# Reordering of the last attention steps across TensorE, VectorE and GpSimd: output-projection tiles, the final attend, and the low-half splits

A Trainium2 kernel in raw Bass, reviewed for correctness before it was run.

## The reference

~~~python
import numpy as np
import jax
import jax.numpy as jnp
def _softmax(x, axis=-1):
    return jax.nn.softmax(x, axis=axis)
def _gelu(x):
    return jax.nn.gelu(x, approximate=True)
def _silu(x):
    return jax.nn.silu(x)
def _sigmoid(x):
    return jax.nn.sigmoid(x)
def _layernorm(x, axis=-1, eps=1e-05):
    m = jnp.mean(x, axis=axis, keepdims=True)
    v = jnp.var(x, axis=axis, keepdims=True)
    return (x - m) / jnp.sqrt(v + eps)
def _scatter_add(tgt, idx, src, axis=0):
    return tgt.at[idx].add(src)
def _segment_sum(src, seg, n):
    return jax.ops.segment_sum(src, seg, n)
kernel_name = 'mk_sandwich_d1_jaxref_r8_c21502'
def setup_inputs(seed: int=0):
    np.random.seed(seed)
    _w = jnp.asarray
    def _L0_attn_setup():
        import jax, jax.numpy as jnp
        import numpy as np
        Q_DIM = 512
        N_HEADS = 32
        HEAD_DIM = 128
        INNER = N_HEADS * HEAD_DIM
        EPS = 1e-06
        def rms_norm(x, w):
            xf = x.astype(jnp.float32)
            var = jnp.mean(xf * xf, axis=-1, keepdims=True)
            return (w.astype(jnp.float32) * xf * jax.lax.rsqrt(var + EPS)).astype(x.dtype)
        key = jax.random.key(seed)
        ks = jax.random.split(key, 12)
        s = 1.0 / np.sqrt(Q_DIM)
        return {'hidden_states': jax.random.normal(ks[0], (2, 256, Q_DIM), dtype=jnp.float32), 'Wq': jax.random.normal(ks[1], (Q_DIM, INNER), dtype=jnp.float32) * s, 'bq': jnp.zeros((INNER,), dtype=jnp.float32), 'Wk': jax.random.normal(ks[2], (Q_DIM, INNER), dtype=jnp.float32) * s, 'bk': jnp.zeros((INNER,), dtype=jnp.float32), 'Wv': jax.random.normal(ks[3], (Q_DIM, INNER), dtype=jnp.float32) * s, 'bv': jnp.zeros((INNER,), dtype=jnp.float32), 'Wo': jax.random.normal(ks[4], (INNER, Q_DIM), dtype=jnp.float32) * s, 'bo': jnp.zeros((Q_DIM,), dtype=jnp.float32), 'gq': jnp.ones((INNER,), dtype=jnp.float32), 'gk': jnp.ones((INNER,), dtype=jnp.float32)}
    _L0_attn_in = _L0_attn_setup()
    def _L0_ffn_setup():
        import jax, jax.numpy as jnp
        import numpy as np
        MAX_THRESHOLD = 1.0 / 8.0
        SCALING = 32.0 / 16.0
        key = jax.random.key(seed)
        ks = jax.random.split(key, 8)
        B_, S, D, O, E, R = (4, 256, 512, 512, 8, 16)
        sd = 1.0 / np.sqrt(D)
        return {'x': jax.random.normal(ks[0], (B_, S, D), jnp.float32), 'W_base': jax.random.normal(ks[1], (O, D), jnp.float32) * sd, 'b_base': jax.random.normal(ks[2], (O,), jnp.float32) * 0.01, 'W_gate': jax.random.normal(ks[3], (E, D), jnp.float32) * sd, 'W_thr': jax.random.normal(ks[4], (1, D), jnp.float32) * sd, 'b_thr': jax.random.normal(ks[5], (1,), jnp.float32) * 0.01, 'A': jax.random.normal(ks[6], (E, R, D), jnp.float32) * sd, 'B': jax.random.normal(ks[7], (O,), jnp.float32)[None, :, None] * jnp.zeros((E, O, R), jnp.float32) + jax.random.normal(jax.random.fold_in(key, 7), (E, O, R), jnp.float32) * (1.0 / np.sqrt(R))}
    _L0_ffn_in = _L0_ffn_setup()
    _d = {'L0_attn_hidden_states': _L0_attn_in['hidden_states'], 'L0_attn_Wq': _L0_attn_in['Wq'], 'L0_attn_bq': _L0_attn_in['bq'], 'L0_attn_Wk': _L0_attn_in['Wk'], 'L0_attn_bk': _L0_attn_in['bk'], 'L0_attn_Wv': _L0_attn_in['Wv'], 'L0_attn_bv': _L0_attn_in['bv'], 'L0_attn_Wo': _L0_attn_in['Wo'], 'L0_attn_bo': _L0_attn_in['bo'], 'L0_attn_gq': _L0_attn_in['gq'], 'L0_attn_gk': _L0_attn_in['gk'], 'L0_ffn_W_base': _L0_ffn_in['W_base'], 'L0_ffn_b_base': _L0_ffn_in['b_base'], 'L0_ffn_W_gate': _L0_ffn_in['W_gate'], 'L0_ffn_W_thr': _L0_ffn_in['W_thr'], 'L0_ffn_b_thr': _L0_ffn_in['b_thr'], 'L0_ffn_A': _L0_ffn_in['A'], 'L0_ffn_B': _L0_ffn_in['B']}
    _x0 = _d['L0_attn_hidden_states']
    _d['L0_attn_hidden_states'] = jax.random.normal(jax.random.fold_in(jax.random.key(seed), 1), (2, 512, 512), dtype=_x0.dtype)
    del _x0
    return _d
def reference(L0_attn_hidden_states, L0_attn_Wq, L0_attn_bq, L0_attn_Wk, L0_attn_bk, L0_attn_Wv, L0_attn_bv, L0_attn_Wo, L0_attn_bo, L0_attn_gq, L0_attn_gk, L0_ffn_W_base, L0_ffn_b_base, L0_ffn_W_gate, L0_ffn_W_thr, L0_ffn_b_thr, L0_ffn_A, L0_ffn_B):
    def _L0_attn_ref(hidden_states, Wq, bq, Wk, bk, Wv, bv, Wo, bo, gq, gk):
        import jax, jax.numpy as jnp
        import numpy as np
        Q_DIM = 512
        N_HEADS = 32
        HEAD_DIM = 128
        INNER = N_HEADS * HEAD_DIM
        EPS = 1e-06
        def rms_norm(x, w):
            xf = x.astype(jnp.float32)
            var = jnp.mean(xf * xf, axis=-1, keepdims=True)
            return (w.astype(jnp.float32) * xf * jax.lax.rsqrt(var + EPS)).astype(x.dtype)
        B, S, _ = hidden_states.shape
        q = hidden_states @ Wq + bq
        k = hidden_states @ Wk + bk
        v = hidden_states @ Wv + bv
        q = rms_norm(q, gq)
        k = rms_norm(k, gk)
        q = q.reshape(B, S, N_HEADS, HEAD_DIM).transpose(0, 2, 1, 3)
        k = k.reshape(B, S, N_HEADS, HEAD_DIM).transpose(0, 2, 1, 3)
        v = v.reshape(B, S, N_HEADS, HEAD_DIM).transpose(0, 2, 1, 3)
        scale = 1.0 / np.sqrt(HEAD_DIM)
        attn = jnp.einsum('bhqd,bhkd->bhqk', q.astype(jnp.float32), k.astype(jnp.float32)) * scale
        attn = jax.nn.softmax(attn, axis=-1)
        out = jnp.einsum('bhqk,bhkd->bhqd', attn, v.astype(jnp.float32))
        out = out.transpose(0, 2, 1, 3).reshape(B, S, INNER).astype(hidden_states.dtype)
        return out @ Wo + bo
    def _L0_ffn_ref(x, W_base, b_base, W_gate, W_thr, b_thr, A, B):
        import jax, jax.numpy as jnp
        import numpy as np
        MAX_THRESHOLD = 1.0 / 8.0
        SCALING = 32.0 / 16.0
        base = jnp.einsum('bsd,od->bso', x, W_base) + b_base
        D = x.shape[-1]
        xf = x.reshape(-1, D)
        gate_logits = jax.nn.softmax(xf @ W_gate.T, axis=-1)
        thresholds = jax.nn.sigmoid(xf @ W_thr.T + b_thr) * MAX_THRESHOLD
        adapted = gate_logits - thresholds
        selected = (adapted >= 0).astype(x.dtype)
        weights = adapted * selected
        wsum = jnp.sum(weights, axis=-1, keepdims=True)
        wsum = jnp.where(wsum == 0, jnp.ones_like(wsum), wsum)
        weights = weights / wsum
        h = jnp.einsum('nd,erd->ner', xf, A)
        moe = jnp.einsum('ner,ne,eor->no', h, weights, B) * SCALING
        out = base + moe.reshape(base.shape)
        return out
    x = L0_attn_hidden_states
    x = x + _layernorm(_L0_attn_ref(_layernorm(x, axis=-1), L0_attn_Wq, L0_attn_bq, L0_attn_Wk, L0_attn_bk, L0_attn_Wv, L0_attn_bv, L0_attn_Wo, L0_attn_bo, L0_attn_gq, L0_attn_gk), axis=-1)
    x = x + _layernorm(_L0_ffn_ref(_layernorm(x, axis=-1), L0_ffn_W_base, L0_ffn_b_base, L0_ffn_W_gate, L0_ffn_W_thr, L0_ffn_b_thr, L0_ffn_A, L0_ffn_B), axis=-1)
    return x
_drawn_inputs = setup_inputs
def setup_inputs(seed=0):
    import zlib
    import numpy as np
    out = dict(_drawn_inputs(seed))
    spreads = {'L0_attn_bq': (0.0, 0.1),
     'L0_attn_bk': (0.0, 0.8),
     'L0_attn_bv': (0.0, 0.1),
     'L0_attn_bo': (0.0, 0.1),
     'L0_attn_gq': (1.0, 0.2),
     'L0_attn_gk': (1.0, 0.2)}
    factors = {'L0_ffn_b_base': 8.0}
    for name, (base, spread) in spreads.items():
        noise = np.random.default_rng([zlib.crc32(name.encode()), seed]).standard_normal(out[name].shape)
        drawn = base * np.exp(spread * noise) if base else spread * noise
        out[name] = jnp.asarray(drawn.astype(out[name].dtype))
    for name, factor in factors.items():
        out[name] = (out[name] * factor).astype(out[name].dtype)
    return out
~~~

## The kernel before

This version passed the check below.

Parts that the change does not touch are left out, as marked.

~~~python
from contextlib import ExitStack
import concourse.bass as bass
from concourse import mybir
F32 = mybir.dt.float32
F32R = mybir.dt.float32r
F16 = mybir.dt.float16
ALU = mybir.AluOpType
ACT = mybir.ActivationFunctionType
AX = mybir.AxisListType
P = 128
def build(nc, x, w_qk, w_vo, tables, bo, w_base, w_in, b_t, b_base, b_thr, out):
    NT = x.shape[0]
    D = x.shape[2]
    C = D // P
    HEADS = w_qk.shape[0]
    INNER = HEADS * P
    PAIRS = HEADS // 2
    TB = NT // 2
    S = TB * P
    TOK = NT * P
    E = 8
    R = P // E
    IN = P + E + 1
    WIDE = 2 * P
    LN_EPS, RMS_EPS = 1e-5, 1e-6
    SCORE_SCALE = float(P) ** -0.5
    assert C == TB == 4 and S == 512
    BY_BATCH = [(par, g) for b in range(2) for par in range(2) for g in (2 * b, 2 * b + 1)]
    vo_top_scratch = nc.dram_tensor("vo_top_scratch", [2, P], F32, kind="Internal").ap()
    qk_top_scratch = nc.dram_tensor("qk_top_scratch", [HEADS, P, 2], F32, kind="Internal").ap()
    q_k_scratch = nc.dram_tensor("q_k_scratch", [HEADS, 2, P, 2, S], F32, kind="Internal").ap()
    with ExitStack() as ctx:
        def sb(name, shape, dt=F32, stack=ctx):
            return stack.enter_context(nc.sbuf_tensor(name, shape, dt))
        def sem(name):
            return ctx.enter_context(nc.semaphore(name))
        ps = ctx.enter_context(nc.psum_tensor("ps", [P, 8, 512], F32))
        SCORE, YB, VB, OB = 0, 4, 6, 7
        X_UP, W_UP, QK_UP, P_UP = 2.0 ** 10, 2.0 ** 14, 2.0 ** 9, 2.0 ** 14
        V_DOWN = 2.0 ** 15 / (D * W_UP * X_UP)
        Q_DOWN = 2.0 ** 14 / (D * W_UP * X_UP)
        O_DOWN = 0.5 / P_UP
        B_UP = W_UP * X_UP * V_DOWN * 0.5 / W_UP
        LEAST = 1e-20
        X = (0, 1, 2, 3, 2, 3, 6, 7)
        SUMS = (5, 5, 7, 1)
        Z = ((4, 5, 6, 7), (7, 6, 7, 6))
        HIDDEN = (2, 2)
        BASE = ((0, 1, 4, 5), (7, 6, 0, 1))
        HW = (6, 4)
# ... lines 51 to 287 left out
        def _(sp):
# ... lines 289 to 316 left out
            def store_qk(h, par, b, count):
# ... lines 318 to 320 left out
                sp.dma_start(q_k_scratch[bass.ds(h, 1), b].rearrange("a p w n -> p (a w) n"),
                             qk_out[:, par, b]).then_inc(stored[par][b], 16)
            def phase_a(i, o, weights=True, tops=True, top=True, unit=3, more=None):
                h, par = 4 * i + o, o % 2
                if tops:
# ... lines 326 to 396 left out
            def load_wo(p):
                sp.wait_ge(wo_lo_ready, 2 * p + 2)
                sp.dma_start(wo_stage[:, :, :], w_vo[bass.ds(p + PAIRS + 1, 1)].rearrange(
                    "a p (h n) -> p (a h) n", h=2)).then_inc(wo_loaded, 16)
            def step(p, s, first=False, weights=True, more=True):
                n = 4 * p + s
                if more:
# ... lines 404 to 411 left out
                if not (first and s < 2):
                    sp.wait_ge(o_product, n - 1)
                    sp.sem_inc(turn_begun, 1)
                sp.dma_start_transpose(pair_k[:, s % 2, 0].rearrange("p i k q -> p (i k) q"),
                                       pair_q[:, 0].rearrange("p i k -> p (i k)")).then_inc(high_turned, 16)
                sp.wait_ge(low_ready, 4 * n + 4)
                sp.sem_inc(turn_begun, 1)
                sp.dma_start_transpose(pair_k[:, s % 2, 1].rearrange("p i k q -> p (i k) q"),
                                       pair_q[:, 1].rearrange("p i k -> p (i k)")).then_inc(low_turned, 16)
            for s in range(4):
                step(0, s, first=True)
# ... lines 423 to 462 left out
        def _(pool):
# ... lines 464 to 544 left out
            ADDED = 4 * HEADS + 4
# ... lines 546 to 560 left out
            def split_o(s, n):
# ... lines 562 to 567 left out
                pool.tensor_tensor(otl[:, sl, cols], o_t[:, sl, :], oth[:, sl, cols],
                                   ALU.subtract).then_inc(otl_ready, 1)
            def step(p, s, par, prepare=True, weights=True):
                n = 4 * p + s
                split_o((s - 2) % 4, n - 2)
                if prepare:
                    scale_k(p + s // 2, (s + 2) % 4)
                if weights:
                    if s == 0:
                        split_wo(p, par, 1, n - 2)
                    if s == 1:
                        split_wv(p + 1, 1 - par, 0, n - 2)
                    if s == 2:
                        split_wv(p + 1, 1 - par, 2, n - 2)
                    if s == 3:
                        split_wo(p + 1, 1 - par, 0, n - 2)
                if prepare:
                    low_k((s + 2) % 4, n + 2)
            split_o(0, 0)
            pool.wait_ge(rms_row_ready, 2)
            scale_k(0, 3)
            last_low_q(2)
            low_k(3, 3)
            scale_k(1, 0)
            split_o(1, 1)
            low_k(0, 4)
            scale_k(1, 1)
            split_wo(1, 1, 0, 1)
            low_k(1, 5)
            last_low_q(3)
            step(1, 0, 1)
            for s in range(1, 4):
                step(1, s, 1)
            with pool.Fori(1, PAIRS // 2 - 1) as i:
                for s in range(4):
                    step(2 * i, s, 0)
                for s in range(4):
                    step(2 * i + 1, s, 1)
            for s in range(4):
                step(PAIRS - 2, s, 0)
            step(PAIRS - 1, 0, 1)
            step(PAIRS - 1, 1, 1, weights=False)
            def low_base(c):
                pool.wait_ge(ffn_hi_ready, c + 1)
                pool.tensor_tensor(wb_lo[:, c, :], wb_stage[:, c, :], f32(wb_hi)[:, c, :],
                                   ALU.subtract).then_inc(ffn_lo_ready, 1)
            low_base(0)
            low_base(1)
            step(PAIRS - 1, 2, 1, prepare=False, weights=False)
            low_base(2)
            low_base(3)
            pool.wait_ge(ffn_hi_ready, C + 1)
            pool.tensor_tensor(bt_lo[:, :], bt_stage, f32(bt_hi[:, :]), ALU.subtract).then_inc(ffn_lo_ready, 1)
            step(PAIRS - 1, 3, 1, prepare=False, weights=False)
            pool.wait_ge(ffn_hi_ready, C + 2)
            pool.tensor_tensor(in_lo, in_stage, f32(in_hi), ALU.subtract).then_inc(ffn_lo_ready, 1)
            split_o(2, 4 * PAIRS - 2)
            def add_ffn(t):
                pool.wait_ge(y_shifted, t + 1)
                pool.wait_ge(ffn_normed, t + 1)
                pool.tensor_tensor(y[:, t, :], y[:, t, :], x_again(t), ALU.add).then_inc(out_ready[0], 1)
            ln_roots(1, 0, TB)
            ln_roots(2, 0, TB)
            ln_roots(1, TB, TB)
            ln_roots(2, TB, TB)
            ln_roots(3, 0, TB)
            pool.wait_ge(out_ready[1], 1)
            add_ffn(0)
            add_ffn(2)
            add_ffn(3)
            for t in range(TB, NT - 1):
                ln_roots(3, t, 1)
            add_ffn(TB)
            add_ffn(TB + 1)
            ln_roots(3, NT - 1, 1)
        @block.scalar
        def _(act):
            def high_wa(h, slot):
                act.wait_ge(qk_up_ready, h + 1)
                for w in range(2):
                    act.activation(wa_hi[:, slot, w], wa_stage[:, slot, w], ACT.Copy,
                                   scale=qk_up[:, slot, w:w + 1]).then_inc(wa_hi_ready, 1)
            def norm_x(*tiles):
                for t in tiles:
                    act.wait_ge(nmr_ready, t // 2 + 1)
                    act.activation(y[:, t, :], y[:, t, :], ACT.Identity, bias=nmr[:, 0, t:t + 1],
                                   scale=rstd[:, 0, t:t + 1]).then_inc(x_normed[0], 1)
            def high_x(b):
                for t in range(TB * b, TB * b + TB):
                    act.wait_ge(x_turned, t + 1)
                    act.activation(xh[:, :, t * P:(t + 1) * P],
                                   ps[:, X[t], :].rearrange("p (c n) -> p c n", c=C), ACT.Copy,
                                   scale=X_UP).then_inc(xh_ready, 1)
            norm_x(0)
            norm_x(2)
            high_x(0)
            high_wa(0, 0)
            high_wa(1, 1)
            norm_x(4)
            norm_x(6)
            high_x(1)
            act.wait_ge(tab_loaded, 16)
# ... lines 670 to 690 left out
            act.wait_ge(bias_ready, 2)
            for pos, (par, g) in enumerate(BY_BATCH):
                if pos == 0 or pos == 2:
                    act.wait_ge(q_b_ready, par + 1)
# ... lines 695 to 729 left out
            for pos, (par, g) in enumerate(BY_BATCH[0:6]):
# ... lines 731 to 737 left out
                item(par, g, 2 + par, 8 * (PAIRS - 1) + pos + 1)
            def evacuate_v(item, tile, bank):
                act.wait_ge(v_product, item)
                act.activation(vh[:, tile:tile + 2, :], ps[:, bank, :].rearrange("p (t n) -> p t n", t=2),
                               ACT.Copy, scale=V_DOWN).then_inc(vh_ready, 1)
            def high_k(s, m):
                act.wait_ge(qk_scaled, m + 1)
                act.activation(k_hi[:, s % 2, :], qk_in[:, s, 0, :], ACT.Copy).then_inc(qk_hi_ready, 1)
            def spread(b, bank):
                act.wait_ge(rms_spread, b + 1)
                act.activation(factors(b), ps[:, bank, :], ACT.Copy, scale=QK_UP).then_inc(rms_row_ready, 1)
            high_k(0, 0)
            spread(0, 4)
# ... lines 751 to 753 left out
            def evacuate_o(h, s, n):
                act.wait_ge(o_product, n + 1)
                act.sem_inc(o_begun, 1)
                act.activation(o_t[:, s % 2, :], ps[:, OB, :], ACT.Identity, bias=tab[:, 4, bass.ds(h, 1)],
                               scale=O_DOWN).then_inc(o_t_ready, 1)
            def last_high():
                act.wait_ge(o_product, 4 * PAIRS)
                act.activation(ps[:, VB, :], ps[:, VB, :], ACT.Identity, bias=tab[:, 4, HEADS - 1:HEADS],
                               scale=O_DOWN).then_inc(last_scaled, 1)
                act.wait_ge(last_scaled, 1)
                act.activation(oth[:, 1, S:2 * S], ps[:, VB, :], ACT.Copy).then_inc(last_high_ready, 1)
            def exponentials(n, sl, i):
                act.wait_ge(max_ready, 4 * n + i + 1)
                act.activation(ps[:, SCORE + i, :], ps[:, SCORE + i, :], ACT.Exp, bias=neg_max[:, sl, i:i + 1],
                               scale=-1.0, accum_out=row_sum[:, sl, i:i + 1]).then_inc(exp_ready, 1)
            def high_halves(n, sl, i, first=False):
                if i == 0:
                    act.wait_ge(inv_ready, n + 1)
                    if not first:
                        act.wait_ge(high_turned, 16 * n)
                act.activation(pair_q[:, 0, i, :], ps[:, SCORE + i, :], ACT.Identity,
                               scale=row_inv[:, sl, i:i + 1]).then_inc(high_ready, 1)
            def output(p, s):
                evacuate_o(2 * p + s % 2 - (0 if s >= 2 else 2), (s - 2) % 4, 4 * p + s - 2)
            def step(p, s, par, weights, value=True, prepare=True):
                n = 4 * p + s
                sl = s % 2
# ... lines 781 to 830 left out
            def wo_part(pair, slot, h, used):
                def one():
                    act.wait_ge(wo_loaded, 16 * pair + 16)
                    if used is not None:
                        act.sem_inc(o_begun, 1)
                        act.wait_ge(y_product, used)
                    split_wo(pair, slot, h)
                return one
# ... lines 839 to 904 left out
            LAST = 4 * PAIRS - 1
# ... lines 906 to 923 left out
        def _(pe):
# ... lines 925 to 928 left out
            pe.wait_ge(const_ready, 5)
            def in_between(bank, count):
                for _ in range(count):
                    pe.matmul(ps[:, bank, :], xh[:, 0, 0:P], xh[:, 0, 0:S], start=True, stop=True)
            def of_constants(bank, count):
                for _ in range(count):
                    pe.matmul(ps[:, bank, 0:2 * P], ident[:, :].bitcast(F16)[:, 0:P], ones[:, :].bitcast(F16),
# ... lines 936 to 949 left out
            def turn_x(b):
                for t in range(TB * b, TB * b + TB):
                    pe.wait_ge(x_normed[t % 2], t // 2 + 1)
                    for c in range(C):
                        ins = pe.transpose(ps[:, X[t], c * P:(c + 1) * P], y[:, t, c * P:(c + 1) * P], ident[:, :])
                    ins.then_inc(x_turned, 1)
            def q_or_k(par, g, slot):
                w, b = g % 2, g // 2
                cols = slice(b * S, (b + 1) * S)
                for c in range(C):
                    ins = three(ps[:, 4 * par + g, :], (wa_hi[:, slot, w, c], wa_lo[:, slot, w, c]),
                                (xh[:, c, cols], xl[:, c, cols]), c == 0, c == C - 1)
                ins.then_inc(qk_product, 1)
            of_constants(4, 24)
            turn_x(0)
# ... lines 965 to 999 left out
            with pe.Fori(1, PAIRS // 2) as i:
                for o in range(-2, 2):
                    phase_a(i, o)
            def v_item(slot, tile, bank):
                for k in range(2):
                    cols = slice((tile + k) * P, (tile + k + 1) * P)
                    for c in range(C):
                        ins = three(ps[:, bank, 2 * P * k:2 * P * (k + 1)], (xh[:, c, cols], xl[:, c, cols]),
                                    (wv_hi[:, slot, c], wv_lo[:, slot, c]), c == 0, c == C - 1)
                ins.then_inc(v_product, 1)
            def column_sums(b, bank):
                for w in range(2):
                    for t in range(TB):
                        col = NT * b + TB * w + t
                        tok = slice((TB * b + t) * P, (TB * b + t + 1) * P)
                        ins = pe.matmul(ps[:, bank, col:col + 1], acc[:, w, tok], ones[:, 0:1],
                                        start=True, stop=True)
                ins.then_inc(col_sums, 1)
            def spread(b, bank):
                pe.wait_ge(rms_ready, b + 1)
                for k in range(TB):
                    col = NT * b + TB + k
                    ins = pe.matmul(ps[:, bank, k * P:(k + 1) * P], rms[:, col:col + 1].broadcast_to([P, P]),
                                    ident[:, :], start=True, stop=True)
                ins.then_inc(rms_spread, 1)
            for pos, (par, g) in enumerate(BY_BATCH):
                if pos == 0 or pos == 2:
# ... lines 1027 to 1037 left out
            pe.wait_ge(var_ready, 5)
            def y_item(slot, tile, bank):
                cols = slice(tile * P, (tile + 1) * P)
                for h in range(2):
                    ins = three(ps[:, bank, :], (oth[:, h, cols], otl[:, h, cols]),
                                (wo_hi[:, slot, h, :], wo_lo[:, slot, h, :]), h == 0, h == 1)
                ins.then_inc(y_product, 1)
            def scores(n, s, first=False):
                sl = s % 2
                queries = pair(qk_in[:, s, 1, :])
                for i in range(TB):
                    if not first:
                        pe.wait_ge(low_ready, 4 * n - 3 + i)
                    rows = slice(i * P, (i + 1) * P)
                    three(ps[:, SCORE + i, :], (queries[:, 0, rows], queries[:, 1, rows]),
                          (k_hi[:, sl, :], k_lo[:, sl, :]), True, True).then_inc(scores_ready, 1)
            def attend(n, sl, b, bank=OB):
                pe.wait_ge(high_turned, 16 * n + 16)
                pe.wait_ge(low_turned, 16 * n + 16)
                d = slice(sl * P, (sl + 1) * P)
                for k in range(TB):
                    ins = three(ps[:, bank, :], (vh[:, TB * b + k, d], vl[:, TB * b + k, d]),
                                (pair_k[:, sl, 0, :, k, :], pair_k[:, sl, 1, :, k, :]), k == 0, k == TB - 1)
                ins.then_inc(o_product, 1)
            def rows(p, s, par, n, wait=True):
                pair, slot = (p, par) if s == 3 else (p - 1, 1 - par)
                pe.wait_ge(otl_ready, n - 1)
                pe.wait_ge(wo_lo_ready, 2 * pair + 2)
                for k in range(2):
                    if wait:
                        pe.wait_ge(y_added, 2 * n - 7 + k)
                    y_item(slot, 2 * ((s + 1) % 4) + k, YB + k)
            def values(p, s, par, n):
                pair, slot = (p + 1, 1 - par) if s == 3 else (p, par)
                pe.wait_ge(wv_lo_ready, 2 * pair + 2)
                pe.wait_ge(vl_ready, n + 1)
                v_item(slot, 2 * ((s + 1) % 4), VB)
            def step(p, s, par):
                n = 4 * p + s
# ... lines 1077 to 1079 left out
                rows(p, s, par, n)
                attend(n - 1, (s - 1) % 2, (s - 1) % 4 // 2)
            pe.wait_ge(qk_lo_ready, 1)
            scores(0, 0, first=True)
            q_or_k(1, 3, 3)
            pe.wait_ge(q_hi_ready, 2 * HEADS)
            pe.wait_ge(wv_lo_ready, 2)
            v_item(0, 0, VB)
            pe.wait_ge(qk_lo_ready, 2)
            scores(1, 1)
            pe.wait_ge(rms_row_ready, 1)
            v_item(0, 2, YB)
            pe.wait_ge(acc_ready, 4 * HEADS + 7)
            column_sums(1, YB + 1)
            pe.wait_ge(vl_ready, 1)
            v_item(0, 4, VB)
            pe.wait_ge(k_out_ready, 2 * HEADS)
            pe.wait_ge(vl_ready, 2)
            attend(0, 0, 0)
            spread(1, YB + 1)
            v_item(0, 6, YB)
            pe.wait_ge(qk_lo_ready, 3)
            scores(2, 2)
            pe.wait_ge(wv_lo_ready, 4)
            pe.wait_ge(vl_ready, 3)
            v_item(1, 0, VB)
            pe.wait_ge(otl_ready, 1)
            attend(1, 1, 0)
            pe.wait_ge(rms_row_ready, 2)
            pe.wait_ge(qk_lo_ready, 4)
            scores(3, 3)
            pe.wait_ge(vl_ready, 4)
            rows(0, 3, 0, 3, wait=False)
            attend(2, 0, 1)
            for s in range(4):
                step(1, s, 1)
            with pe.Fori(1, PAIRS // 2 - 1) as i:
                for s in range(4):
                    step(2 * i, s, 0)
                for s in range(4):
                    step(2 * i + 1, s, 1)
            for s in range(4):
                step(PAIRS - 2, s, 0)
            step(PAIRS - 1, 0, 1)
            step(PAIRS - 1, 1, 1)
            N = 4 * PAIRS - 2
            pe.wait_ge(qk_lo_ready, N + 1)
            scores(N, 2)
            values(PAIRS - 1, 2, 1, N)
            pe.wait_ge(otl_ready, N - 1)
            attend(N - 1, 1, 0)
            pe.wait_ge(qk_lo_ready, N + 2)
            scores(N + 1, 3)
            pe.wait_ge(y_added, 2 * N - 6)
            y_item(0, 6, YB)
            y_item(0, 7, YB + 1)
            pe.wait_ge(otl_ready, N)
            pe.wait_ge(wo_lo_ready, 2 * PAIRS)
            pe.wait_ge(vl_ready, N + 2)
            y_item(1, 0, VB)
            for k in range(2):
                pe.wait_ge(y_added, 2 * N - 5 + k)
                y_item(1, k + 1, YB + k)
            pe.wait_ge(low_ready, 4 * N + 5)
            y_item(1, 3, SCORE)
            attend(N, 0, 1)
            pe.wait_ge(y_added, 2 * N - 3)
            attend(N + 1, 1, 1, bank=VB)
            def last_rows(h):
                for t in range(TB):
                    cols = slice((TB + t) * P, (TB + t + 1) * P)
                    ins = three(ps[:, SCORE + t, :], (oth[:, h, cols], otl[:, h, cols]),
                                (wo_hi[:, 1, h, :], wo_lo[:, 1, h, :]), h == 0, h == 1)
                    if h == 1:
                        ins.then_inc(y_product, 1)
            pe.wait_ge(otl_ready, N + 1)
            pe.wait_ge(y_added, 2 * N)
            last_rows(0)
            pe.wait_ge(last_low_ready, 1)
            last_rows(1)
            in_between(OB, 8)
            def turn_z(b, tiles):
                for k in tiles:
                    pe.wait_ge(z_ready[k % 2], 2 * b + k // 2 + 1)
                    for c in range(C):
                        ins = pe.transpose(ps[:, Z[b][k], c * P:(c + 1) * P],
                                           z[:, k, c * P:(c + 1) * P], ident[:, :])
                    ins.then_inc(z_turned, 1)
            def hidden(b, tiles):
                for k in tiles:
                    t = TB * b + k
                    pe.wait_ge(zl_ready, t + 1)
                    cols = slice(t * P, (t + 1) * P)
                    half = slice(WIDE * (k % 2), WIDE * (k % 2 + 1))
                    for c in range(C):
                        rhs = slice(c * IN, c * IN + WIDE)
                        ins = three(ps[:, HIDDEN[b] + k // 2, half], (zh[:, c, cols], zl[:, c, cols]),
                                    (in_hi[:, rhs], in_lo[:, rhs]), c == 0, c == C - 1)
                    if k == TB - 1:
                        ins.then_inc(hidden_ready, 1)
            def base(b, k, parts=range(C)):
                cols = slice((TB * b + k) * P, (TB * b + k + 1) * P)
                for c in parts:
                    three(ps[:, BASE[b][k], :], (zh[:, c, cols], zl[:, c, cols]),
                          (wb_hi[:, c, :], wb_lo[:, c, :]), c == 0, False)
            def turn_hw(b):
                pe.wait_ge(hw_ready, b + 1)
                for k in range(TB):
                    ins = pe.transpose(ps[:, HW[b], k * P:(k + 1) * P], hw[:, b, k * P:(k + 1) * P], ident[:, :])
                ins.then_inc(hw_turned, 1)
            def experts(b, k):
                pe.wait_ge(hw_lo_ready, b + 1)
                cols = slice(k * P, (k + 1) * P)
                three(ps[:, BASE[b][k], :], (hw_hi[:, b, cols], hw_lo[:, b, cols]), (bt_hi[:, :], bt_lo[:, :]),
                      False, True).then_inc(ffn_product, 1)
            turn_z(0, range(TB))
            pe.wait_ge(ffn_lo_ready, 2 + C)
            pe.wait_ge(y_added, 2 * N + 2)
            hidden(0, range(TB))
            pe.wait_ge(y_added, 2 * N + TB)
            for k in range(TB):
                base(0, k)
            turn_hw(0)
            turn_z(1, (0,))
            pe.wait_ge(hw_lo_ready, 1)
            turn_z(1, (1,))
# ... lines 1206 to 1224 left out
        def _(dve):
            links, measured, roots = [0], [0], [0]
            def link(ins):
                links[0] += 1
                ins.then_inc(chain, 1)
                dve.wait_ge(chain, links[0])
            def y_tile(t):
                return y[:, t, :]
            def tile_stats(src, stage, t):
                dve.bn_stats(stats[:, stage, t, :], src(t)).then_inc(stats_ready, 1)
            def tile_moments(stage, t):
# ... lines 1236 to 1238 left out
            def moments(src, stage, tiles, before=None):
                for j, t in enumerate(tiles):
                    if before:
                        before(t)
                    tile_stats(src, stage, t)
                    if j:
                        tile_moments(stage, tiles[j - 1])
# ... lines 1246 to 1254 left out
            def offsets(stage, t, k):
                tiles = slice(t, t + k)
                wait_roots()
                dve.scalar_tensor_tensor(out=nmr[:, stage, tiles], in0=mv[:, stage, tiles, 0], scalar=-1.0,
                                         in1=rstd[:, stage, tiles], op0=ALU.mult,
                                         op1=ALU.mult).then_inc(nmr_ready, 1)
            def largest_qk(h, par, slot, count, first=False):
                dve.wait_ge(wa_loaded[slot], count)
                dve.tensor_reduce(qk_top[:, par, :], wa_stage[:, slot].rearrange("p w c n -> p w (c n)"), AX.X,
# ... lines 1264 to 1351 left out
            def x_moments(t):
                moments(y_tile, 0, (t, t + 1), before=lambda t: dve.wait_ge(x_loaded[t], 16))
                variances(0, t, 2)
            def largest_of_first(w):
# ... lines 1356 to 1490 left out
            phase_a(PAIRS // 2 - 1, 1, top=False)
            def mean_squares(b, bank):
                cols = slice(NT * b, NT * b + NT)
                dve.wait_ge(col_sums, b + 1)
# ... lines 1495 to 1522 left out
            scores_down(1, 1, 1, 0)
            def first_keys(b, bank):
                dve.wait_ge(rms_spread, b + 1)
                dve.wait_ge(qk_loaded[2 * b], 16)
# ... lines 1527 to 1536 left out
            out_factors()
            def split_v(item, tile, bank):
                dve.wait_ge(vh_ready, item)
                dve.scalar_tensor_tensor(out=vl[:, tile:tile + 2, :],
                                         in0=ps[:, bank, :].rearrange("p (t n) -> p t n", t=2),
                                         scalar=V_DOWN, in1=vh[:, tile:tile + 2, :], op0=ALU.mult,
                                         op1=ALU.subtract).then_inc(vl_ready, 1)
            def add_y(count, tile, bank, to=None):
                dve.wait_ge(y_product, count)
                to = tile if to is None else to
                return dve.scalar_tensor_tensor(out=y[:, tile, :], in0=ps[:, bank, :], scalar=y_down[:, :],
# ... lines 1548 to 1559 left out
            def inverses(n, sl):
# ... lines 1561 to 1563 left out
                dve.tensor_scalar(row_inv[:, sl, :], row_rec[:, sl, :], P_UP, None,
                                  ALU.mult).then_inc(inv_ready, 1)
            def low_halves(n, sl, i, first=False):
                dve.wait_ge(high_ready, 4 * n + i + 1)
                if i == 0 and not first:
                    dve.wait_ge(low_turned, 16 * n)
                dve.scalar_tensor_tensor(out=pair_q[:, 1, i, :], in0=ps[:, SCORE + i, :],
                                         scalar=row_inv[:, sl, i:i + 1],
                                         in1=pair_q[:, 0, i, :], op0=ALU.mult,
                                         op1=ALU.subtract).then_inc(low_ready, 1)
            def add_rows(s, n, to=None):
                for k in range(2):
                    add_y(2 * n - 5 + k, 2 * ((s + 1) % 4) + k, YB + k, to).then_inc(y_added, 1)
            def step(p, s, par, value=True, rows=True, down=True, to=None):
                n = 4 * p + s
# ... lines 1579 to 1614 left out
            inverses(2, 0)
            split_v(4, 6, YB)
            for i in range(TB):
                low_halves(2, 0, i)
            scores_down(3, 1, 1, 1)
            step(0, 3, 0, rows=False)
            dve.wait_ge(y_down_ready, 1)
            dve.wait_ge(y_set, 16)
# ... lines 1623 to 1659 left out
                dve.wait_ge(hidden_ready, b + 1)
                if b == 0:
                    dve.wait_ge(thr_loaded, 16)
                link(dve.tensor_reduce(g_s[:, 2, gb], both(b)[:, :, P:P + E], AX.X, ALU.max))
                dve.tensor_tensor(g_e[:, gb, :], both(b)[:, :, P:P + E], over_experts(b, 2),
                                  ALU.subtract).then_inc(gate_in, 1)
                dve.tensor_scalar(g_s[:, 0, gb], both(b)[:, :, P + E], thr_bias[:, 0:1], None,
                                  ALU.add).then_inc(gate_in, 1)
            def gates(b):
                gb = slice(TB * b, TB * b + TB)
                dve.wait_ge(gate_exp, 2 * b + 2)
                dve.tensor_scalar(g_s[:, 5, gb], g_s[:, 1, gb], 8.0, 8.0, ALU.mult, ALU.add)
                link(dve.tensor_reduce(g_s[:, 3, gb], g_e[:, gb, :], AX.X, ALU.add))
                dve.reciprocal(g_s[:, 6, gb], g_s[:, 5, gb])
                link(dve.reciprocal(g_s[:, 4, gb], g_s[:, 3, gb]))
                link(dve.tensor_tensor(g_p[:, gb, :], g_e[:, gb, :], over_experts(b, 4), ALU.mult))
                link(dve.tensor_tensor(g_w[:, gb, :], g_p[:, gb, :], over_experts(b, 6), ALU.subtract))
                link(dve.tensor_scalar(g_p[:, gb, :], g_w[:, gb, :], 0.0, 2.0, ALU.max, ALU.mult))
                link(dve.tensor_reduce(g_s[:, 7, gb], g_p[:, gb, :], AX.X, ALU.add))
                link(dve.tensor_scalar(g_s[:, 8, gb], g_s[:, 7, gb], 0.0, None, ALU.is_equal))
                link(dve.scalar_tensor_tensor(out=g_s[:, 9, gb], in0=g_s[:, 7, gb], scalar=0.5,
                                              in1=g_s[:, 8, gb], op0=ALU.mult, op1=ALU.add))
                link(dve.reciprocal(g_s[:, 7, gb], g_s[:, 9, gb]))
                link(dve.tensor_tensor(g_w[:, gb, :], g_p[:, gb, :], over_experts(b, 7), ALU.mult))
                dve.tensor_tensor(hw[:, b, :].rearrange("p (t e r) -> p t e r", e=E, r=R),
                                  both(b)[:, :, 0:P].rearrange("p t (e r) -> p t e r", r=R),
                                  g_w[:, gb, :].unsqueeze(3).broadcast_to([P, TB, E, R]),
                                  ALU.mult).then_inc(hw_ready, 1)
            def low_hw(b):
                dve.wait_ge(hw_hi_ready, b + 1)
                dve.tensor_tensor(hw_lo[:, b, :], ps[:, HW[b], :], f32(hw_hi[:, b, :]),
                                  ALU.subtract).then_inc(hw_lo_ready, 1)
            def add_bias(t):
                dve.wait_ge(ffn_product, t + 1)
                return dve.tensor_tensor(x_again(t), ps[:, BASE[t // TB][t % TB], :], bb, ALU.add)
            def add_ffn(t):
                dve.wait_ge(y_shifted, t + 1)
                dve.wait_ge(ffn_normed, t + 1)
                dve.tensor_tensor(y[:, t, :], y[:, t, :], x_again(t), ALU.add).then_inc(out_ready[1], 1)
            N = 4 * PAIRS - 2
            step(PAIRS - 1, 2, 1)
            maxima(N + 1, 1)
            added = 2 * N - 6
            add_y(added + 1, 6, YB).then_inc(y_added, 1)
            inverses(N + 1, 1)
            add_y(added + 2, 7, YB + 1).then_inc(y_added, 1)
            for i in range(TB):
                low_halves(N + 1, 1, i)
            added += 2
            for t, bank in enumerate((VB, YB, YB + 1, SCORE)):
                add_y(added + t + 1, t, bank).then_inc(y_added, 1)
                if t:
                    dve.wait_ge(y_added, added + t)
                    tile_stats(y_tile, 1, t - 1)
            added += TB
            dve.wait_ge(y_added, added)
            tile_stats(y_tile, 1, TB - 1)
            for t in range(TB):
                tile_moments(1, t)
            variances(1, 0, TB)
            offsets(1, 0, TB)
            moments(y_tile, 2, (0, 1), before=add_x)
            last_low()
            moments(y_tile, 2, (2, 3), before=add_x)
            variances(2, 0, TB)
            for t in (TB + 2, TB + 3):
                add_y(added + t - TB + 1, t, SCORE + t - TB).then_inc(y_added, 1)
            offsets(2, 0, TB)
            make_z(0)
            for t in (TB, TB + 1):
                add_y(added + t - TB + 1, t, SCORE + t - TB).then_inc(y_added, 1)
            dve.wait_ge(y_added, added + TB)
            moments(y_tile, 1, range(TB, NT), before=lambda t: low_z(t - TB, 0))
            variances(1, TB, TB)
            offsets(1, TB, TB)
            gate_arguments(0)
            moments(y_tile, 2, range(TB, NT), before=add_x)
            variances(2, TB, TB)
            gates(0)
            offsets(2, TB, TB)
            make_z(1)
            low_hw(0)
            low_z(0, 1)
            dve.wait_ge(bb_loaded, 16)
            for t in range(TB):
                if t == 1:
                    low_z(1, 1)
                add_bias(t).then_inc(ffn_read, 1)
            low_z(2, 1)
            dve.wait_ge(ffn_read, TB)
            moments(x_again, 3, range(TB), before=lambda t: low_z(3, 1) if t == 2 else None)
            variances(3, 0, TB)
            gate_arguments(1)
            offsets(3, 0, TB)
            gates(1)
            add_ffn(1)
            low_hw(1)
            for t in range(TB, NT):
                link(add_bias(t))
                moments(x_again, 3, (t,))
                variances(3, t, 1)
                if t > TB:
                    offsets(3, t - 1, 1)
            t = NT - 1
            link(dve.tensor_scalar(x_again(t), x_again(t), mv[:, 3, t, 0:1], None, ALU.subtract))
            add_ffn(t - 1)
# ... lines 1766 to 1769 left out
def kernel(L0_attn_hidden_states, L0_attn_Wq, L0_attn_bq, L0_attn_Wk, L0_attn_bk, L0_attn_Wv, L0_attn_bv,
# ... lines 1771 to 1776 left out
    D, C = x.shape[-1], x.shape[-1] // P
# ... lines 1778 to 1804 left out
    }
    nc = bacc.Bacc("TRN2", target_bir_lowering=False, num_devices=1)
    arrays = {name: np.ascontiguousarray(a) for name, a in arrays.items()}
    aps = [nc.dram_tensor(name, a.shape, mybir.dt.from_np(a.dtype), kind="ExternalInput").ap()
           for name, a in arrays.items()]
    out = nc.dram_tensor("out", arrays["x"].shape, F32, kind="ExternalOutput").ap()
# ... lines 1811 to 1814 left out
~~~

## The change

The change shortens the hand-over from attention to the feed-forward layer. The previous pair's tile 7 projection is held back so that TensorE can produce the last pair's tiles 0 to 3 sooner. The last attend is unrolled so that its products with the high half of the probabilities start before the low half has been transposed. VectorE follows the new tile order and adds tile 7 once the first layer-norm variances are under way. GpSimd splits the earlier head output sooner and holds the last one until the delayed tile has been read, and the filler matmuls go.

~~~diff
--- before.py
+++ after.py
@@ -615,13 +615,14 @@
             low_base(1)
             step(PAIRS - 1, 2, 1, prepare=False, weights=False)
             low_base(2)
             low_base(3)
+            step(PAIRS - 1, 3, 1, prepare=False, weights=False)
             pool.wait_ge(ffn_hi_ready, C + 1)
             pool.tensor_tensor(bt_lo[:, :], bt_stage, f32(bt_hi[:, :]), ALU.subtract).then_inc(ffn_lo_ready, 1)
-            step(PAIRS - 1, 3, 1, prepare=False, weights=False)
             pool.wait_ge(ffn_hi_ready, C + 2)
             pool.tensor_tensor(in_lo, in_stage, f32(in_hi), ALU.subtract).then_inc(ffn_lo_ready, 1)
+            pool.wait_ge(y_product, 8 * PAIRS - 4)
             split_o(2, 4 * PAIRS - 2)
             def add_ffn(t):
                 pool.wait_ge(y_shifted, t + 1)
                 pool.wait_ge(ffn_normed, t + 1)
@@ -1131,34 +1132,42 @@
             pe.wait_ge(qk_lo_ready, N + 2)
             scores(N + 1, 3)
             pe.wait_ge(y_added, 2 * N - 6)
             y_item(0, 6, YB)
-            y_item(0, 7, YB + 1)
             pe.wait_ge(otl_ready, N)
             pe.wait_ge(wo_lo_ready, 2 * PAIRS)
             pe.wait_ge(vl_ready, N + 2)
             y_item(1, 0, VB)
-            for k in range(2):
-                pe.wait_ge(y_added, 2 * N - 5 + k)
-                y_item(1, k + 1, YB + k)
+            y_item(1, 1, YB + 1)
+            pe.wait_ge(y_added, 2 * N - 5)
+            y_item(1, 2, YB)
             pe.wait_ge(low_ready, 4 * N + 5)
             y_item(1, 3, SCORE)
             attend(N, 0, 1)
             pe.wait_ge(y_added, 2 * N - 3)
-            attend(N + 1, 1, 1, bank=VB)
+            y_item(0, 7, YB + 1)
+            pe.wait_ge(high_turned, 16 * N + 32)
+            for k in range(TB):
+                for v in (vh, vl):
+                    pe.matmul(ps[:, VB, :], v[:, TB + k, P:2 * P], pair_k[:, 1, 0, :, k, :],
+                              start=k == 0 and v is vh, stop=False)
+            pe.wait_ge(low_turned, 16 * N + 32)
+            for k in range(TB):
+                ins = pe.matmul(ps[:, VB, :], vh[:, TB + k, P:2 * P], pair_k[:, 1, 1, :, k, :],
+                                start=False, stop=k == TB - 1)
+            ins.then_inc(o_product, 1)
             def last_rows(h):
                 for t in range(TB):
                     cols = slice((TB + t) * P, (TB + t + 1) * P)
                     ins = three(ps[:, SCORE + t, :], (oth[:, h, cols], otl[:, h, cols]),
                                 (wo_hi[:, 1, h, :], wo_lo[:, 1, h, :]), h == 0, h == 1)
                     if h == 1:
                         ins.then_inc(y_product, 1)
             pe.wait_ge(otl_ready, N + 1)
-            pe.wait_ge(y_added, 2 * N)
+            pe.wait_ge(y_added, 2 * N - 1)
             last_rows(0)
             pe.wait_ge(last_low_ready, 1)
             last_rows(1)
-            in_between(OB, 8)
             def turn_z(b, tiles):
                 for k in tiles:
                     pe.wait_ge(z_ready[k % 2], 2 * b + k // 2 + 1)
                     for c in range(C):
@@ -1701,23 +1710,24 @@
             maxima(N + 1, 1)
             added = 2 * N - 6
             add_y(added + 1, 6, YB).then_inc(y_added, 1)
             inverses(N + 1, 1)
-            add_y(added + 2, 7, YB + 1).then_inc(y_added, 1)
+            add_y(added + 2, 0, VB).then_inc(y_added, 1)
             for i in range(TB):
                 low_halves(N + 1, 1, i)
-            added += 2
-            for t, bank in enumerate((VB, YB, YB + 1, SCORE)):
+            added += 1
+            for t, bank in ((1, YB + 1), (2, YB), (3, SCORE)):
                 add_y(added + t + 1, t, bank).then_inc(y_added, 1)
-                if t:
-                    dve.wait_ge(y_added, added + t)
-                    tile_stats(y_tile, 1, t - 1)
+                dve.wait_ge(y_added, added + t)
+                tile_stats(y_tile, 1, t - 1)
             added += TB
             dve.wait_ge(y_added, added)
             tile_stats(y_tile, 1, TB - 1)
             for t in range(TB):
                 tile_moments(1, t)
             variances(1, 0, TB)
+            added += 1
+            add_y(added, 7, YB + 1).then_inc(y_added, 1)
             offsets(1, 0, TB)
             moments(y_tile, 2, (0, 1), before=add_x)
             last_low()
             moments(y_tile, 2, (2, 3), before=add_x)
~~~

## The check

The check is the build for the chip, then a run in the instruction-level simulator with its race detector on. The run must end, and the outputs must be finite and agree with the reference within bounds. The ways it can end:

A. it passes
B. a data race: two accesses to the same memory (SBUF, PSUM or DRAM) that nothing orders, a PSUM bank conflict among them
C. a semaphore race: a wait that different increments can meet, or an increment or clear that is not ordered with a wait and can change what the wait sees
D. deadlock or hang: instructions wait on each other for ever, whether the build finds the cycle, the simulator stops, or the run times out
E. NaN or inf turns up in an output or on the way
F. wrong values: finite, but they differ from the reference by more than the check allows
G. a read of memory that was never written or still holds another tile's data, or an access out of bounds
H. the build refuses the kernel: no space, an operand or instruction that the hardware rules do not allow, or a check of the builder such as low-precision accumulation
I. the chip stops the program with an error

## The review, before the run

With 32 heads, PAIRS = 16 and N = 62. `rows` runs for n = 3 to 61, so `y_product` is 118 on entry to the tail.

**Counts of y_product.** TensorE now issues tile 6 (119), `y_item(1, 0, VB)` (120), `y_item(1, 1, YB + 1)` (121), `y_item(1, 2, YB)` (122), `y_item(1, 3, SCORE)` (123) and `y_item(0, 7, YB + 1)` (124). `last_rows` gives 125 to 128. VectorE takes 119 for tile 6 and 120 for tile 0 from VB. With `added` = 119 the loop takes 121, 122 and 123 from YB+1, YB and SCORE. Then 124 is tile 7 from YB+1. Every count names the right tile and bank. `added` ends at 124 as before, so the unchanged waits at 126 and 128 keep their meaning.

**Bank reuse.**
- YB+1 for tile 1: its old content was read by count 118, and `2 * N - 6` is 118.
- YB for tile 2: the wait `2 * N - 5` = 119 is tile 6's add.
- YB+1 for tile 7 and VB for the last attend: `2 * N - 3` = 121 covers both the add from VB (120) and the add from YB+1 (121).
- SCORE for `last_rows`: `2 * N - 1` = 123 is the add of tile 3. The other SCORE banks are covered through `low_turned`.
- Bank 5 in `turn_z(0, ...)`: TensorE no longer waits directly for add 124 first. The `z_ready` chain starts from VectorE's later `offsets(2, 0, TB)`, after add 124 in that queue. In-order completion on VectorE is already relied on in `gates`, where an unlinked write of `g_s[:, 5, gb]` is read after a later link.

**oth and otl.** Tile 7 of pair 14 is now read after `attend(N, 0, 1)`. The old ordering through `o_product` therefore no longer protects batch 1, head 0 from `split_o(2, 4 * PAIRS - 2)`. The new `pool.wait_ge(y_product, 8 * PAIRS - 4)` waits for 124, exactly that tile. Head 1 is written by `last_high` after `o_product` 64, which follows tile 7 in TensorE order.

**The unrolled attend.** It issues vh·high, vl·high and vh·low over the same slices as `attend(N + 1, 1, 1)`. There is one `start`, one `stop` on the last matmul, and one `o_product` increment. `16 * N + 32` = 1024 is the full count of both transposes. Only the accumulation order changes.

**Deadlock.** VectorE's `add_y(added + 2, 0, VB)` now stands before `low_halves(N + 1, 1, i)`.
- That add needs `y_item(1, 0, VB)`, hence `otl_ready` 62, hence `split_o(1, 61)`, ScalarE's evacuation of output 61 and `low_base(3)`.
- Output 61 needs `o_product` 62, which precedes this tail. `inverses(N + 1, 1)` is already issued, so `high_halves` of step 63 can run.
- Moving the last GpSimd step ahead of `bt_lo` removes one dependency from this path.
- A cycle could come from a hidden load for `low_base` standing behind the last low transpose. The pairing of those splits with steps 61 and 62 makes that unlikely.
- GpSimd's wait for 124 needs only adds up to 121, and TensorE needs `split_o(62)` only afterwards.

**Same-engine dependencies.** Waits at 120, 121, 122 and 123 precede the statistics of tiles 0 to 3. The two adds into y tile 7 have many completed waits between them.

**Filler matmuls.** `in_between(OB, 8)` signalled nothing, so its removal takes away no increment.

**Least trust.** `wo_hi` and `wo_lo` slot 0 are now read until `y_product` 124 instead of 120. If an omitted feed-forward buffer reuses that storage behind a wait for 120, it would race. No visible line does so: the last projection split is pair 15 in slot 1, and the feed-forward low splits name other buffers.

Chances: A 0.82, B 0.08, C 0.01, D 0.05, E 0.005, F 0.015, G 0.005, H 0.01, I 0.005.

Forecast: A

## The result

The version passed the check. It also gave the right result on a Trainium2 chip.

## An earlier try

An earlier version of this change failed with a data race:

~~~text
RaceCondition: Single-core race (core 0)
WRITE(oth) without proper synchronization with prior op READ(oth) which is PE instruction #5435, but this WRITE is only synchronized with PE instructions through #5433.
Prior Instruction I-5201 :  PE Matmult out=[dt.float32@ps_set+2560:[[4096, 128], [1, 512]]] in=[dt.float16@wo_lo_set:[[2048, 128], [1, 512]], dt.float16@oth_set+896:[[2048, 128], [1, 128]]] start_tensor_calc=False stop_tensor_calc=False tile_size=(128, 128) tile_position=(0, 0) 
Current Instruction I-1412 :  PL TensorCopy out=[dt.float16@oth_set+512:[[2048, 128], [1, 512]]] in=[dt.float32@o_t_set:[[1024, 128], [1, 512]]]  update:S[oth_ready]++1
~~~

From that version to this one:

~~~diff
--- before.py
+++ after.py
@@ -615,18 +615,19 @@
             low_base(1)
             step(PAIRS - 1, 2, 1, prepare=False, weights=False)
             low_base(2)
             low_base(3)
             step(PAIRS - 1, 3, 1, prepare=False, weights=False)
             pool.wait_ge(ffn_hi_ready, C + 1)
             pool.tensor_tensor(bt_lo[:, :], bt_stage, f32(bt_hi[:, :]), ALU.subtract).then_inc(ffn_lo_ready, 1)
             pool.wait_ge(ffn_hi_ready, C + 2)
             pool.tensor_tensor(in_lo, in_stage, f32(in_hi), ALU.subtract).then_inc(ffn_lo_ready, 1)
+            pool.wait_ge(y_product, 8 * PAIRS - 4)
             split_o(2, 4 * PAIRS - 2)
             def add_ffn(t):
                 pool.wait_ge(y_shifted, t + 1)
                 pool.wait_ge(ffn_normed, t + 1)
                 pool.tensor_tensor(y[:, t, :], y[:, t, :], x_again(t), ALU.add).then_inc(out_ready[0], 1)
             ln_roots(1, 0, TB)
             ln_roots(2, 0, TB)
             ln_roots(1, TB, TB)
             ln_roots(2, TB, TB)
~~~

## Which parts matter

Each of these was run through the same check:

- the change without its part at lines 1140 to 1147 (from `for k in range(2):`) of the kernel before: failed with a data race ("PsumBankConflict: PSUM bank conflict (core 0): DVE READ(ps) and the earlier PE WRITE(ps) both use PSUM bank 5, partitions 0-31, and nothing orders them: the earlier instruction is PE instruction #5415 and engine DVE is only synchronized with PE instructions through #5409. Two engines may not access one 2048-byte PSUM bank within the same 32-partition quadrant at the same time, reads included and whether or not their bytes overlap (here partitions 0-127 on PE and 0-127 on DVE): the bank is one single-ported RAM per partition and the hardware does not arbi")
- the change without its part at lines 1156 to 1156 (from `pe.wait_ge(y_added, 2 * N)`) of the kernel before: passed the check
- the change without its part at lines 1705 to 1720 (from `add_y(added + 2, 7, YB + 1).then_inc(y_added, 1)`) of the kernel before: failed with a data race ("PsumBankConflict: PSUM bank conflict (core 0): DVE READ(ps) and the earlier PE WRITE(ps) both use PSUM bank 5, partitions 0-31, and nothing orders them: the earlier instruction is PE instruction #5406 and engine DVE is only synchronized with PE instructions through #5403. Two engines may not access one 2048-byte PSUM bank within the same 32-partition quadrant at the same time, reads included and whether or not their bytes overlap (here partitions 0-127 on PE and 0-127 on DVE): the bank is one single-ported RAM per partition and the hardware does not arbi")

## Why

PAIRS is 16 and N is 62, so `y_product` is 118 when the tail begins. The change keeps four hand-overs right.

**`oth`, batch 1, head 0.** `split_o(2, 4 * PAIRS - 2)` overwrites columns 512 to 1023 of head 0 in `oth` and `otl`. The delayed `y_item(0, 7, YB + 1)` reads columns 896 to 1023 there. In the kernel before, tile 7 came ahead of `attend(N, 0, 1)`, so GpSimd was safe through `o_product` 63 and `evacuate_o`. After the move that chain ends one step too early.

The earlier try shows this. GpSimd was synchronised only through #5433, and the read was #5435. If `three` issues three matmuls, a projection tile is six and an attend twelve. Counting on from #5403 as the end of tile 0 puts tiles 1, 2 and 3 at #5409, #5415 and #5421, and the attend at #5433. #5435 is then the second matmul of tile 7, and its operands `wo_lo_set` and `oth_set+896` agree.

The fix is `pool.wait_ge(y_product, 8 * PAIRS - 4)`, which is 124, tile 7's own count. A wait for 123 would pass at tile 3 (not run).

**`oth`, head 1.** Tile 7 also reads head 1, which `last_high` writes after `o_product` 64. Tile 7 stands before the last attend, so that count covers it. Placed after the attend, it would lose that order (not run).

**PSUM banks against counts.** `y_product` carries no tile name, so each add on VectorE must wait for at least the count that its own tile has in TensorE's order. TensorE gives 119 to 124 for tiles 6, 0, 1, 2, 3 and 7, in YB, VB, YB+1, YB, SCORE and YB+1. VectorE consumes them in that order. Two runs show what a mismatch does:
- With the old VectorE order, count 120 was taken for bank 5 while TensorE could still be writing tile 1 there. VectorE was ordered only through #5403 and the conflict was with #5406.
- With the old TensorE block, in which tile 7 was then not issued at all, tile 2 went to YB+1 as count 122, but VectorE read bank 5 at 121. The conflict was #5415 against #5409.

**Bank reuse.** `pe.wait_ge(y_added, 2 * N - 3)` is 121. It covers the add from VB (120) and tile 1's add from YB+1 (121), so the last attend and tile 7 may write there. `pe.wait_ge(y_added, 2 * N - 1)` is 123, tile 3's add from SCORE, which `last_rows` overwrites. Keeping the old wait for 124 also passed, so the relaxation is not needed for correctness.

Bank 5 is written again by `turn_z`. Before it stand `pe.wait_ge(last_low_ready, 1)` and the `z_ready` waits, both fed by work later in VectorE's queue than add 124.

**No cycle.** GpSimd's wait for 124 stands before its last `split_o`. On the way to tile 7 TensorE's visible waits reach no further than `otl_ready` 62 and `y_added` 121 on those two counters, and it needs that last split (`otl_ready` 63) afterwards.

**The unrolled attend.** If `three` forms high·high, high·low and low·high, the same twelve products go into VB under one `start`, with one `o_product` increment. The waits for 1024 are the full counts of both transposes.

**Not settled.** No run isolates the unrolling, the earlier GpSimd step or the removed `in_between(OB, 8)`. The bodies of `three`, `split_o`, `last_low` and `make_z` are partly or wholly left out, so their places in these chains are inferred. Nothing shown measures speed.

## On a chip

The version also gave the right result on a Trainium2 chip, as the result states. Same-engine VectorE dependencies deserve a check of their own: the Trainium skill's page "VectorE: DVE Perf Modes" says that the pipeline drain does not by itself make a same-engine read after a write safe, and nothing shown says how far the race detector covers this. How far one chip run covers other timings is settled by nothing shown.

## The review in hindsight

The forecast was right, and the deciding step was the one on `oth`: "The old ordering through `o_product` therefore no longer protects batch 1, head 0". That is the race of the earlier try. The review closed it with the right line and number, 124. It also matched every `y_product` count with tile and bank on both engines, which is what the two failing partial runs break.

One point could have been tighter. For bank 5 before `turn_z`, it relied on the `z_ready` chain. TensorE's own `pe.wait_ge(last_low_ready, 1)` is an earlier gate, because `last_low()` follows add 124 in VectorE's queue. Both rest on VectorE order.

On deadlock it stopped at "makes that unlikely" for the `low_base` loads. That hedge was fair, since the loads are in lines left out. The place named as least trusted, the storage of `wo_hi` and `wo_lo` slot 0, caused no failure in the passing run.

## What to carry to other kernels

When a read is moved later in one engine's queue, list every writer of its operands on other engines and check whether their waits reach the new place. A wait that covered the read only through queue order can be lost without any change in the writer's code. When a shared counter stands for a sequence of tiles, write out count, tile and bank for producer and consumer side by side, because reordering only one side can make the consumer touch a PSUM bank still being written.
